# A change to a kernel

A Trainium2 kernel in Tile for eight cores. Each change is traced through the code before it is run; then its result is given, and at the end why.

## The inputs

From the reference program:

~~~python
kernel_name = 'mk_cond_seq_d1_seqx_r4_b30a02'
~~~

The reference program's inputs, by name, type and shape, before any split over the cores:

~~~text
x: bfloat16 [2, 1024, 256]
cond_1024: bfloat16 [2, 256]
L0_cond_norm1_w: bfloat16 [256]
L0_cond_film1_w: bfloat16 [256, 512]
L0_cond_film1_b: bfloat16 [512]
L0_cond_q_w: bfloat16 [256, 256]
L0_cond_q_b: bfloat16 [256]
L0_cond_k_w: bfloat16 [256, 256]
L0_cond_k_b: bfloat16 [256]
L0_cond_v_w: bfloat16 [256, 256]
L0_cond_v_b: bfloat16 [256]
L0_cond_proj_w: bfloat16 [256, 256]
L0_cond_proj_b: bfloat16 [256]
L0_cond_norm2_w: bfloat16 [256]
L0_cond_film2_w: bfloat16 [256, 512]
L0_cond_film2_b: bfloat16 [512]
L0_cond_mlp_w1: bfloat16 [256, 1024]
L0_cond_mlp_b1: bfloat16 [1024]
L0_cond_mlp_w2: bfloat16 [1024, 256]
L0_cond_mlp_b2: bfloat16 [256]
~~~

## The kernel

This version passes the check below.

~~~python
from concourse import bass, mybir
from concourse.libnrt import (
    PhysicalAddress,
    get_dma_mask_from_physical,
    logical_to_physical_core_id,
)
from concourse.masks import make_identity
F32 = mybir.dt.float32
BF16 = mybir.dt.bfloat16
ACT = mybir.ActivationFunctionType
ALU = mybir.AluOpType
AX = mybir.AxisListType
PRE = "L0_cond_"
def input_shard_spec():
    return {"x": ("core_a", None, None), "cond_1024": ("core_a", None)}
def kernel(tc, ins, outs):
    nc = tc.nc
    out = outs[0]
    x = ins["x"]
    w = {k[len(PRE):]: v for k, v in ins.items() if k.startswith(PRE)}
    cond = ins["cond_1024"]
    with (
        tc.sbuf_pool(name="const", bufs=1) as cp,
        tc.sbuf_pool(name="work", bufs=2) as wp,
        tc.psum_pool(name="ps", bufs=4) as ps,
        tc.psum_pool(name="acc", bufs=2) as pacc,
    ):
        vec = cp.tile([26, 128], BF16, name="vec")
        own = cp.tile([128, 2, 256], BF16, name="own")
        xr = cp.tile([128, 8, 256], BF16, name="xr")
        wt = {}
        for name, cols in (("q_w", 256), ("k_w", 256), ("v_w", 256), ("proj_w", 256),
                           ("film1_w", 512), ("film2_w", 512), ("mlp_w1", 1024)):
            wt[name] = cp.tile([128, 2, cols], BF16, name=name)
        w2 = cp.tile([128, 8, 256], BF16, name="w2")
        brow = cp.tile([1, 2, 256], BF16, name="brow")
        def rows(ap, n):
            return ap[:].rearrange("(r c) -> r c", r=n)
        def wload(eng, name):
            eng.dma_start(out=wt[name][:], in_=w[name][:, :].rearrange("(k p) c -> p k c", p=128))
        pid = nc.sync.partition_id()
        nc.sync.dma_start(
            out=own[:],
            in_=x[0, bass.ds((pid % 4) * 256, 256), :].rearrange("(p t) d -> p t d", t=2),
        )
        nc.scalar.dma_start(out=vec[24:26, :], in_=cond[0, :].rearrange("(r c) -> r c", r=2))
        wload(nc.scalar, "film1_w")
        nc.gpsimd.dma_start(out=vec[0:2, :], in_=rows(w["norm1_w"], 2))
        nc.gpsimd.dma_start(out=vec[2:6, :], in_=rows(w["film1_b"], 4))
        nc.gpsimd.dma_start(out=vec[6:8, :], in_=rows(w["q_b"], 2))
        wload(nc.sync, "q_w")
        wload(nc.sync, "k_w")
        xv = x[0].rearrange("(p t) d -> p t d", t=8)
        nc.sync.dma_start(out=xr[:], in_=xv)
        nc.gpsimd.dma_start(out=vec[8:10, :], in_=rows(w["v_b"], 2))
        nc.gpsimd.dma_start(out=vec[10:12, :], in_=rows(w["norm2_w"], 2))
        nc.gpsimd.dma_start(out=vec[12:16, :], in_=rows(w["film2_b"], 4))
        nc.gpsimd.dma_start(out=vec[16:24, :], in_=rows(w["mlp_b1"], 8))
        wload(nc.sync, "v_w")
        wload(nc.sync, "proj_w")
        wload(nc.scalar, "film2_w")
        nc.gpsimd.dma_start(out=brow[:, 0, :], in_=w["proj_b"][:].unsqueeze(0))
        nc.gpsimd.dma_start(out=brow[:, 1, :], in_=w["mlp_b2"][:].unsqueeze(0))
        wload(nc.sync, "mlp_w1")
        nc.sync.dma_start(out=w2[:], in_=w["mlp_w2"][:, :].rearrange("(k p) c -> p k c", p=128))
        ident = cp.tile([128, 128], BF16, name="ident")
        make_identity(nc, ident[:])
        ones = cp.tile([1, 128], BF16, name="ones")
        nc.vector.memset(ones[:], 1.0)
        mhalf = cp.tile([128, 8], F32, name="mhalf")
        nc.vector.memset(mhalf[:], -0.5)
        def transpose(dst_ps, src):
            nc.tensor.transpose(dst_ps, src, ident[: src.shape[0], : src.shape[0]])
        def rstd(dst, ss):
            n = ss.shape[1]
            t = wp.tile([128, n], F32, name="rst")
            nc.vector.tensor_scalar(t[:], ss, 1.0 / 256, 1e-6, op0=ALU.mult, op1=ALU.add)
            nc.gpsimd.tensor_tensor(out=dst, in0=t[:], in1=mhalf[:, :n], op=ALU.pow)
        vps = ps.tile([128, 26], BF16, name="vps", tag="ps")
        transpose(vps[:], vec[:])
        vc = cp.tile([128, 26], F32, name="vc")
        nc.vector.tensor_copy(vc[:], vps[:])
        condc = cp.tile([128, 2], BF16, name="condc")
        nc.vector.tensor_copy(condc[:], vps[:, 24:26])
        def film(fw, b0, nw0, tag):
            fps = ps.tile([128, 4], F32, name="fps", tag="ps")
            for c in range(4):
                for k in range(2):
                    nc.tensor.matmul(fps[:, c:c + 1], lhsT=fw[:, k, c * 128:(c + 1) * 128],
                                     rhs=condc[:, k:k + 1], start=(k == 0), stop=(k == 1))
            ss = cp.tile([128, 4], F32, name="ss" + tag)
            nc.vector.tensor_tensor(out=ss[:], in0=fps[:], in1=vc[:, b0:b0 + 4], op=ALU.add)
            a = cp.tile([128, 2], F32, name="a" + tag)
            nc.vector.scalar_tensor_tensor(out=a[:], in0=ss[:, 0:2], scalar=1.0,
                                           in1=vc[:, nw0:nw0 + 2], op0=ALU.add, op1=ALU.mult)
            return a, ss[:, 2:4]
        a1, s1 = film(wt["film1_w"], 2, 0, "1")
        s1b = cp.tile([128, 2], BF16, name="s1b")
        nc.vector.tensor_copy(s1b[:], s1)
        a1s = cp.tile([128, 2], F32, name="a1s")
        nc.vector.tensor_scalar(a1s[:], a1[:], 1.0 / 16, None, op0=ALU.mult)
        a2, s2 = film(wt["film2_w"], 12, 10, "2")
        def wT(name):
            t = cp.tile([128, 2, 256], BF16, name=name + "T")
            for k in range(2):
                p = ps.tile([128, 256], BF16, name="wtp", tag="ps")
                for j in range(2):
                    transpose(p[:, j * 128:(j + 1) * 128], wt[name][:, j, k * 128:(k + 1) * 128])
                nc.vector.tensor_copy(t[:, k, :], p[:])
            return t
        wqT = wT("q_w")
        wkT = wT("k_w")
        wvT = wT("v_w")
        G = cp.tile([128, 2, 256], BF16, name="G")
        wvp = cp.tile([128, 2, 256], BF16, name="wvp")
        for dst, l, r in ((G, wqT, wkT), (wvp, wvT, wt["proj_w"])):
            for d in range(2):
                p = ps.tile([128, 256], F32, name="gps", tag="ps")
                for j in range(2):
                    nc.tensor.matmul(p[:], lhsT=l[:, j, d * 128:(d + 1) * 128], rhs=r[:, j, :],
                                     start=(j == 0), stop=(j == 1))
                nc.vector.tensor_scalar(dst[:, d, :], p[:], a1[:, d:d + 1], None, op0=ALU.mult)
        def col_mm(lhs, rhs, add, tag):
            p = ps.tile([128, 2], F32, name="cps", tag="ps")
            for m in range(2):
                for k in range(2):
                    nc.tensor.matmul(p[:, m:m + 1], lhsT=lhs[:, k, m * 128:(m + 1) * 128],
                                     rhs=rhs[:, k:k + 1], start=(k == 0), stop=(k == 1))
            c = cp.tile([128, 2], BF16, name=tag)
            nc.vector.tensor_tensor(out=c[:], in0=p[:], in1=add, op=ALU.add)
            return c
        cq = col_mm(wt["q_w"], s1b, vc[:, 6:8], "cq")
        cv = col_mm(wt["v_w"], s1b, vc[:, 8:10], "cv")
        gps = ps.tile([128, 2], F32, name="cps", tag="ps")
        for m in range(2):
            for k in range(2):
                nc.tensor.matmul(gps[:, m:m + 1], lhsT=wkT[:, k, m * 128:(m + 1) * 128],
                                 rhs=cq[:, k:k + 1], start=(k == 0), stop=(k == 1))
        gcol = cp.tile([128, 2], F32, name="gcol")
        nc.vector.tensor_tensor(out=gcol[:], in0=gps[:], in1=a1s[:], op=ALU.mult)
        def normed(dst, src, n, tag):
            ss = cp.tile([128, n], F32, name="ssq" + tag)
            junk = wp.tile([128, 256], BF16, name="junk")
            for t in range(n):
                nc.vector.tensor_tensor_reduce(out=junk[:], in0=src[:, t, :], in1=src[:, t, :],
                                               scale=1.0, scalar=0.0, op0=ALU.mult, op1=ALU.add,
                                               accum_out=ss[:, t:t + 1])
            r = cp.tile([128, n], F32, name="r" + tag)
            rstd(r[:], ss[:])
            for t in range(n):
                nc.vector.tensor_scalar(dst[:, t, :], src[:, t, :], r[:, t:t + 1], None, op0=ALU.mult)
        xo = cp.tile([128, 2, 256], BF16, name="xo")
        normed(xo, own, 2, "o")
        xoT = cp.tile([128, 2, 256], BF16, name="xoT")
        for d in range(2):
            p = ps.tile([128, 256], BF16, name="xop", tag="ps")
            for t in range(2):
                transpose(p[:, t * 128:(t + 1) * 128], xo[:, t, d * 128:(d + 1) * 128])
            nc.vector.tensor_copy(xoT[:, d, :], p[:])
        PT = cp.tile([128, 2, 256], BF16, name="PT")
        for e in range(2):
            p = ps.tile([128, 256], F32, name="ptp", tag="ps")
            for d in range(2):
                nc.tensor.matmul(p[:], lhsT=G[:, d, e * 128:(e + 1) * 128], rhs=xoT[:, d, :],
                                 start=(d == 0), stop=(d == 1))
            nc.vector.tensor_scalar(PT[:, e, :], p[:], a1s[:, e:e + 1], gcol[:, e:e + 1],
                                    op0=ALU.mult, op1=ALU.add)
        xn = cp.tile([128, 8, 256], BF16, name="xn")
        normed(xn, xr, 8, "k")
        xnT = cp.tile([128, 2, 1024], BF16, name="xnT")
        for t in range(8):
            p = ps.tile([128, 2, 128], BF16, name="xnp", tag="ps")
            for d in range(2):
                transpose(p[:, d, :], xn[:, t, d * 128:(d + 1) * 128])
            nc.scalar.copy(xnT[:, :, t * 128:(t + 1) * 128], p[:])
        cvb = cp.tile([128, 2, 128], BF16, name="cvb")
        nc.vector.tensor_copy(cvb[:], cv[:].unsqueeze(2).to_broadcast([128, 2, 128]))
        cyp = ps.tile([128, 256], F32, name="cyp", tag="ps")
        for k in range(2):
            nc.tensor.matmul(cyp[:], lhsT=cvb[:, k, :], rhs=wt["proj_w"][:, k, :], start=(k == 0), stop=False)
        nc.tensor.matmul(cyp[:], lhsT=ones[:], rhs=brow[:, 0, :], start=False, stop=True)
        xres = cp.tile([128, 2, 256], F32, name="xres")
        for t in range(2):
            nc.vector.tensor_tensor(out=xres[:, t, :], in0=cyp[:], in1=own[:, t, :], op=ALU.add)
        AT = cp.tile([128, 8, 256], BF16, name="AT")
        rL = cp.tile([128, 2], F32, name="rL")
        for t in range(2):
            sp = pacc.tile([128, 1024], F32, name="sp", tag="acc")
            for h in range(2):
                for e in range(2):
                    nc.tensor.matmul(sp[:, h * 512:(h + 1) * 512], lhsT=PT[:, e, t * 128:(t + 1) * 128],
                                     rhs=xnT[:, e, h * 512:(h + 1) * 512], start=(e == 0), stop=(e == 1))
            mx = wp.tile([128, 1], F32, name="mx")
            nc.vector.tensor_reduce(out=mx[:], in_=sp[:], axis=AX.X, op=ALU.max, negate=True)
            A = wp.tile([128, 8, 128], BF16, name="A")
            L = wp.tile([128, 1], F32, name="L")
            nc.scalar.activation(out=A[:], in_=sp[:].rearrange("p (a b) -> p a b", a=8), func=ACT.Exp, bias=mx[:], accum_out=L[:])
            nc.vector.reciprocal(rL[:, t:t + 1], L[:])
            for h in range(2):
                p = ps.tile([128, 4, 128], BF16, name="atp", tag="ps")
                for j in range(4):
                    transpose(p[:, j, :], A[:, h * 4 + j, :])
                nc.vector.tensor_copy(AT[:, h * 4:h * 4 + 4, t * 128:(t + 1) * 128], p[:])
        UT = cp.tile([128, 2, 256], BF16, name="UT")
        for e in range(2):
            p = ps.tile([128, 256], F32, name="utp", tag="ps")
            for m in range(8):
                nc.tensor.matmul(p[:], lhsT=xn[:, m, e * 128:(e + 1) * 128], rhs=AT[:, m, :],
                                 start=(m == 0), stop=(m == 7))
            nc.vector.tensor_copy(UT[:, e, :], p[:])
        x1 = cp.tile([128, 2, 256], F32, name="x1")
        h2T = cp.tile([128, 2, 256], BF16, name="h2T")
        for t in range(2):
            p = ps.tile([128, 256], F32, name="yp", tag="ps")
            for e in range(2):
                nc.tensor.matmul(p[:], lhsT=UT[:, e, t * 128:(t + 1) * 128], rhs=wvp[:, e, :],
                                 start=(e == 0), stop=(e == 1))
            nc.vector.scalar_tensor_tensor(out=x1[:, t, :], in0=p[:], scalar=rL[:, t:t + 1], in1=xres[:, t, :],
                                           op0=ALU.mult, op1=ALU.add)
            junk = wp.tile([128, 256], BF16, name="junk2")
            ss = wp.tile([128, 1], F32, name="ss2")
            nc.scalar.activation(out=junk[:], in_=x1[:, t, :], func=ACT.Square, accum_out=ss[:])
            r2 = wp.tile([128, 1], F32, name="r2")
            rstd(r2[:], ss[:])
            x2 = wp.tile([128, 256], BF16, name="x2")
            nc.vector.tensor_scalar(x2[:], x1[:, t, :], r2[:], None, op0=ALU.mult)
            p2 = ps.tile([128, 2, 128], BF16, name="x2p", tag="ps")
            for d in range(2):
                transpose(p2[:, d, :], x2[:, d * 128:(d + 1) * 128])
                nc.vector.tensor_scalar(h2T[:, d, t * 128:(t + 1) * 128], p2[:, d, :], a2[:, d:d + 1], s2[:, d:d + 1],
                                        op0=ALU.mult, op1=ALU.add)
        g = cp.tile([128, 8, 256], BF16, name="g")
        for j in range(8):
            p = ps.tile([128, 256], F32, name="m1p", tag="ps")
            for d in range(2):
                nc.tensor.matmul(p[:], lhsT=wt["mlp_w1"][:, d, j * 128:(j + 1) * 128], rhs=h2T[:, d, :],
                                 start=(d == 0), stop=(d == 1))
            nc.scalar.activation(out=g[:, j, :], in_=p[:], func=ACT.Gelu, bias=vc[:, 16 + j:17 + j])
        res = cp.tile([128, 2, 256], BF16, name="res")
        for t in range(2):
            p = pacc.tile([128, 256], F32, name="m2p", tag="acc")
            nc.tensor.matmul(p[:], lhsT=ones[:], rhs=brow[:, 1, :], start=True, stop=False)
            for j in range(8):
                nc.tensor.matmul(p[:], lhsT=g[:, j, t * 128:(t + 1) * 128], rhs=w2[:, j, :],
                                 start=False, stop=(j == 7))
            nc.vector.tensor_tensor(out=res[:, t, :], in0=p[:], in1=x1[:, t, :], op=ALU.add)
        every = cp.tile([128, 7, 2, 256], BF16, name="every")
        oflat = out[:, :, :].rearrange("b n d -> (b n) d").rearrange("(r p t) d -> p r t d", p=128, t=2)
        with tc.collective(replica_groups=[list(range(8))], shared_outs=[every[:]], sems=1) as cc:
            for arm in tc.SwitchCoreId([mybir.EngineType.Pool, mybir.EngineType.SP], n=128):
                rank = arm.logical % 8
                if rank == 0:
                    cc.wait_entry_barrier(synchronizes=[every[:]])
                    inc = 0
                    for r in range(1, 8):
                        src = logical_to_physical_core_id(arm.logical + r)
                        inc += get_dma_mask_from_physical(src, arm.pa.phys).bit_count()
                    nc.sync.dma_start(out=oflat[:, 0], in_=res[:])
                    cc.wait_inc(cc.sems[0], inc, acquire=[every[:]])
                    nc.sync.dma_start(out=oflat[:, 1:8], in_=every[:])
                else:
                    root = PhysicalAddress.from_phys(logical_to_physical_core_id(arm.logical - rank))
                    cc.remote_dma(every[:, rank - 1], res[:], remote_sem=cc.sems[0], pid=root.pnc,
                                  routing_id=root.rid,
                                  dma_engine_mask=get_dma_mask_from_physical(arm.pa.phys, root.phys))
~~~

## The check

Each version is built for the chip and then run in the instruction-level simulator with its race detector on. The run must end, and the outputs must be finite and agree with the reference within bounds. A version can fail by a data race, a semaphore race, a deadlock, NaN or inf, wrong values, a read of memory that it has not written, or a refusal by the build. The simulator fills memory that was never written with NaN and refuses most reads of bytes that still belong to an earlier tile. Tile gives a tile its slot at its first write; tiles of one tag take their slots in the order in which the code first writes them, while other ready work may be reordered; a deadlock over slots is found when the kernel is built.

## Change 1, to the kernel above

~~~diff
--- before.py
+++ after.py
@@ -10,6 +10,7 @@
 ACT = mybir.ActivationFunctionType
 ALU = mybir.AluOpType
 AX = mybir.AxisListType
+ENG = mybir.EngineType
 PRE = "L0_cond_"
 def input_shard_spec():
     return {"x": ("core_a", None, None), "cond_1024": ("core_a", None)}
@@ -21,11 +22,33 @@
     cond = ins["cond_1024"]
     with (
         tc.sbuf_pool(name="const", bufs=1) as cp,
-        tc.sbuf_pool(name="work", bufs=2) as wp,
-        tc.psum_pool(name="ps", bufs=4) as ps,
-        tc.psum_pool(name="acc", bufs=2) as pacc,
+        tc.sbuf_pool(name="junk", bufs=6) as jp,
+        tc.psum_pool(name="pss", bufs=3) as pss,
+        tc.psum_pool(name="psu", bufs=2) as psu,
+        tc.psum_pool(name="psm", bufs=3) as psm,
+        tc.manual_schedule(),
     ):
-        vec = cp.tile([26, 128], BF16, name="vec")
+        every = cp.tile([128, 2, 7, 256], BF16, name="every")
+        groups = [list(range(8))]
+        ident = cp.tile([128, 128], BF16, name="ident")
+        make_identity(nc, ident[:])
+        wz = cp.tile([128, 512], BF16, name="wz")
+        nc.vector.memset(wz[:], 0.0)
+        ones = cp.tile([1, 128], BF16, name="ones")
+        nc.vector.memset(ones[:], 1.0)
+        epsb = cp.tile([128, 1], F32, name="epsb")
+        nc.vector.memset(epsb[:], 1e-6)
+        lnw = cp.tile([128, 1], F32, name="lnw")
+        nc.scalar.activation(out=lnw[:], in_=epsb[:], func=ACT.Ln)
+        def warm(n, cols=512):
+            for _ in range(n):
+                p = psu.tile([128, 512], F32, name="wp", tag="u")
+                nc.tensor.matmul(p[:, :cols], lhsT=wz[:, :128], rhs=wz[:, :cols], start=True, stop=True)
+        condr = cp.tile([2, 128], BF16, name="condr")
+        vecA = cp.tile([8, 128], BF16, name="vecA")
+        vecB = cp.tile([8, 128], BF16, name="vecB")
+        b1r = cp.tile([4, 2, 128], BF16, name="b1r")
+        brow = cp.tile([1, 2, 256], BF16, name="brow")
         own = cp.tile([128, 2, 256], BF16, name="own")
         xr = cp.tile([128, 8, 256], BF16, name="xr")
         wt = {}
@@ -33,221 +56,282 @@
                            ("film1_w", 512), ("film2_w", 512), ("mlp_w1", 1024)):
             wt[name] = cp.tile([128, 2, cols], BF16, name=name)
         w2 = cp.tile([128, 8, 256], BF16, name="w2")
-        brow = cp.tile([1, 2, 256], BF16, name="brow")
         def rows(ap, n):
             return ap[:].rearrange("(r c) -> r c", r=n)
         def wload(eng, name):
             eng.dma_start(out=wt[name][:], in_=w[name][:, :].rearrange("(k p) c -> p k c", p=128))
-        pid = nc.sync.partition_id()
-        nc.sync.dma_start(
+        xv = x[0].rearrange("(p t) d -> p t d", t=8)
+        def xload(eng, c):
+            eng.dma_start(out=xr[:, 2 * c:2 * c + 2, :], in_=xv[:, 2 * c:2 * c + 2, :])
+        pid = nc.scalar.partition_id()
+        nc.scalar.dma_start(
             out=own[:],
             in_=x[0, bass.ds((pid % 4) * 256, 256), :].rearrange("(p t) d -> p t d", t=2),
         )
-        nc.scalar.dma_start(out=vec[24:26, :], in_=cond[0, :].rearrange("(r c) -> r c", r=2))
-        wload(nc.scalar, "film1_w")
-        nc.gpsimd.dma_start(out=vec[0:2, :], in_=rows(w["norm1_w"], 2))
-        nc.gpsimd.dma_start(out=vec[2:6, :], in_=rows(w["film1_b"], 4))
-        nc.gpsimd.dma_start(out=vec[6:8, :], in_=rows(w["q_b"], 2))
+        nc.scalar.dma_start(out=vecA[0:2, :], in_=rows(w["norm1_w"], 2))
+        nc.scalar.dma_start(out=vecA[2:6, :], in_=rows(w["film1_b"], 4))
+        nc.scalar.dma_start(out=vecA[6:8, :], in_=rows(w["q_b"], 2))
+        nc.sync.dma_start(out=condr[:], in_=cond[0, :].rearrange("(r c) -> r c", r=2))
         wload(nc.sync, "q_w")
         wload(nc.sync, "k_w")
-        xv = x[0].rearrange("(p t) d -> p t d", t=8)
-        nc.sync.dma_start(out=xr[:], in_=xv)
-        nc.gpsimd.dma_start(out=vec[8:10, :], in_=rows(w["v_b"], 2))
-        nc.gpsimd.dma_start(out=vec[10:12, :], in_=rows(w["norm2_w"], 2))
-        nc.gpsimd.dma_start(out=vec[12:16, :], in_=rows(w["film2_b"], 4))
-        nc.gpsimd.dma_start(out=vec[16:24, :], in_=rows(w["mlp_b1"], 8))
+        wload(nc.sync, "film1_w")
+        for c in range(2):
+            xload(nc.sync, c)
         wload(nc.sync, "v_w")
         wload(nc.sync, "proj_w")
-        wload(nc.scalar, "film2_w")
-        nc.gpsimd.dma_start(out=brow[:, 0, :], in_=w["proj_b"][:].unsqueeze(0))
-        nc.gpsimd.dma_start(out=brow[:, 1, :], in_=w["mlp_b2"][:].unsqueeze(0))
+        for c in range(2, 4):
+            xload(nc.sync, c)
+        wload(nc.sync, "film2_w")
         wload(nc.sync, "mlp_w1")
         nc.sync.dma_start(out=w2[:], in_=w["mlp_w2"][:, :].rearrange("(k p) c -> p k c", p=128))
-        ident = cp.tile([128, 128], BF16, name="ident")
-        make_identity(nc, ident[:])
-        ones = cp.tile([1, 128], BF16, name="ones")
-        nc.vector.memset(ones[:], 1.0)
-        mhalf = cp.tile([128, 8], F32, name="mhalf")
-        nc.vector.memset(mhalf[:], -0.5)
-        def transpose(dst_ps, src):
-            nc.tensor.transpose(dst_ps, src, ident[: src.shape[0], : src.shape[0]])
-        def rstd(dst, ss):
-            n = ss.shape[1]
-            t = wp.tile([128, n], F32, name="rst")
-            nc.vector.tensor_scalar(t[:], ss, 1.0 / 256, 1e-6, op0=ALU.mult, op1=ALU.add)
-            nc.gpsimd.tensor_tensor(out=dst, in0=t[:], in1=mhalf[:, :n], op=ALU.pow)
-        vps = ps.tile([128, 26], BF16, name="vps", tag="ps")
-        transpose(vps[:], vec[:])
-        vc = cp.tile([128, 26], F32, name="vc")
-        nc.vector.tensor_copy(vc[:], vps[:])
-        condc = cp.tile([128, 2], BF16, name="condc")
-        nc.vector.tensor_copy(condc[:], vps[:, 24:26])
-        def film(fw, b0, nw0, tag):
-            fps = ps.tile([128, 4], F32, name="fps", tag="ps")
-            for c in range(4):
+        with tc.collective(replica_groups=groups, shared_outs=[every[:]], sems=2) as cc:
+            nc.gpsimd.dma_start(out=vecB[0:2, :], in_=rows(w["v_b"], 2))
+            nc.gpsimd.dma_start(out=vecB[2:4, :], in_=rows(w["norm2_w"], 2))
+            nc.gpsimd.dma_start(out=vecB[4:8, :], in_=rows(w["film2_b"], 4))
+            nc.gpsimd.dma_start(out=brow[:, 0, :], in_=w["proj_b"][:].unsqueeze(0))
+            nc.gpsimd.dma_start(out=b1r[:], in_=w["mlp_b1"][:].rearrange("(i k p) -> k i p", i=2, k=4))
+            nc.gpsimd.dma_start(out=brow[:, 1, :], in_=w["mlp_b2"][:].unsqueeze(0))
+            def transpose(dst_ps, src):
+                nc.tensor.transpose(dst_ps, src, ident[: src.shape[0], : src.shape[0]])
+            def columns(src, n, name):
+                p = psm.tile([128, n], BF16, name="colp", tag="m")
+                transpose(p[:], src[:])
+                c = cp.tile([128, n], F32, name=name)
+                nc.vector.tensor_copy(c[:], p[:])
+                return c
+            def wT(name, engine):
+                p = psm.tile([128, 2, 256], BF16, name="wtp", tag="m")
                 for k in range(2):
-                    nc.tensor.matmul(fps[:, c:c + 1], lhsT=fw[:, k, c * 128:(c + 1) * 128],
-                                     rhs=condc[:, k:k + 1], start=(k == 0), stop=(k == 1))
-            ss = cp.tile([128, 4], F32, name="ss" + tag)
-            nc.vector.tensor_tensor(out=ss[:], in0=fps[:], in1=vc[:, b0:b0 + 4], op=ALU.add)
-            a = cp.tile([128, 2], F32, name="a" + tag)
-            nc.vector.scalar_tensor_tensor(out=a[:], in0=ss[:, 0:2], scalar=1.0,
-                                           in1=vc[:, nw0:nw0 + 2], op0=ALU.add, op1=ALU.mult)
-            return a, ss[:, 2:4]
-        a1, s1 = film(wt["film1_w"], 2, 0, "1")
-        s1b = cp.tile([128, 2], BF16, name="s1b")
-        nc.vector.tensor_copy(s1b[:], s1)
-        a1s = cp.tile([128, 2], F32, name="a1s")
-        nc.vector.tensor_scalar(a1s[:], a1[:], 1.0 / 16, None, op0=ALU.mult)
-        a2, s2 = film(wt["film2_w"], 12, 10, "2")
-        def wT(name):
-            t = cp.tile([128, 2, 256], BF16, name=name + "T")
+                    for j in range(2):
+                        transpose(p[:, k, j * 128:(j + 1) * 128], wt[name][:, j, k * 128:(k + 1) * 128])
+                t = cp.tile([128, 2, 256], BF16, name=name + "T")
+                engine(t[:], p[:])
+                return t
+            def merge(l, r):
+                p = psm.tile([128, 2, 256], F32, name="gps", tag="m")
+                for d in range(2):
+                    for j in range(2):
+                        nc.tensor.matmul(p[:, d, :], lhsT=l[:, j, d * 128:(d + 1) * 128], rhs=r[:, j, :],
+                                         start=(d == 0 and j == 0), stop=(j == 1), skip_group_check=True)
+                return p
+            def film(fw, condc, bias, nw, tag):
+                fps = psm.tile([128, 4], F32, name="fps", tag="m")
+                for c in range(4):
+                    for k in range(2):
+                        nc.tensor.matmul(fps[:, c:c + 1], lhsT=fw[:, k, c * 128:(c + 1) * 128],
+                                         rhs=condc[:, k:k + 1], start=(k == 0), stop=(k == 1))
+                ss = cp.tile([128, 4], F32, name="fss" + tag)
+                nc.vector.tensor_tensor(out=ss[:], in0=fps[:], in1=bias, op=ALU.add)
+                a = cp.tile([128, 2], F32, name="a" + tag)
+                nc.vector.scalar_tensor_tensor(out=a[:], in0=ss[:, 0:2], scalar=1.0, in1=nw,
+                                               op0=ALU.add, op1=ALU.mult)
+                return a, ss[:, 2:4]
+            def matvec(lhs, rhs):
+                p = psm.tile([128, 2], F32, name="cps", tag="m")
+                for m in range(2):
+                    for k in range(2):
+                        nc.tensor.matmul(p[:, m:m + 1], lhsT=lhs[:, k, m * 128:(m + 1) * 128],
+                                         rhs=rhs[:, k:k + 1], start=(k == 0), stop=(k == 1))
+                return p
+            def sumsq_dve(dst, src):
+                j = jp.tile([128, 256], BF16, name="jd", tag="jd")
+                nc.vector.tensor_tensor_reduce(out=j[:], in0=src, in1=src, scale=1.0, scalar=0.0,
+                                               op0=ALU.mult, op1=ALU.add, accum_out=dst)
+            def sumsq_act(dst, src):
+                j = jp.tile([128, 256], BF16, name="ja", tag="ja")
+                nc.scalar.activation(out=j[:], in_=src, func=ACT.Square, accum_out=dst)
+            def ln_ms(dst, ss):
+                nc.scalar.activation(out=dst, in_=ss, func=ACT.Ln, scale=1.0 / 256, bias=epsb[:])
+            xT = cp.tile([128, 2, 8, 128], BF16, name="xT")
+            def xtrans(c, copy):
+                p = psm.tile([128, 2, 2, 128], BF16, name="xtp", tag="m")
+                for d in range(2):
+                    for t in range(2):
+                        transpose(p[:, d, t, :], xr[:, 2 * c + t, d * 128:(d + 1) * 128])
+                copy(xT[:, :, 2 * c:2 * c + 2, :], p[:])
+            warm(5)
+            cps = psm.tile([128, 2], BF16, name="condp", tag="m")
+            transpose(cps[:], condr[:])
+            condc = cp.tile([128, 2], BF16, name="condc")
+            nc.vector.tensor_copy(condc[:], cps[:])
+            wqT = wT("q_w", nc.vector.tensor_copy)
+            wkT = wT("k_w", nc.vector.tensor_copy)
+            warm(1)
+            ssq = cp.tile([128, 10], F32, name="ssq")
+            lnv = cp.tile([128, 10], F32, name="lnv")
+            rr = cp.tile([128, 10], F32, name="rr")
+            gp = merge(wqT, wkT)
+            G = cp.tile([128, 2, 256], BF16, name="G")
+            nc.scalar.copy(G[:], gp[:])
+            warm(1)
+            sumsq_dve(ssq[:, 8:9], own[:, 0, :])
+            sumsq_act(ssq[:, 9:10], own[:, 1, :])
+            ln_ms(lnv[:, 8:10], ssq[:, 8:10])
+            nc.scalar.activation(out=rr[:, 8:10], in_=lnv[:, 8:10], func=ACT.Exp, scale=-0.5)
+            vcA = columns(vecA, 8, "vcA")
+            a1, s1 = film(wt["film1_w"], condc, vcA[:, 2:6], vcA[:, 0:2], "1")
+            a1s = cp.tile([128, 2], F32, name="a1s")
+            nc.vector.tensor_scalar(a1s[:], a1[:], 1.0 / 16, None, op0=ALU.mult)
+            bqc = cp.tile([128, 2], BF16, name="bqc")
+            nc.vector.tensor_copy(bqc[:], vcA[:, 6:8])
+            gk = matvec(wkT, bqc)
+            gcol = cp.tile([128, 2], F32, name="gcol")
+            nc.vector.tensor_tensor(out=gcol[:], in0=gk[:], in1=a1s[:], op=ALU.mult)
+            xo = cp.tile([128, 2, 256], BF16, name="xo")
+            for t in range(2):
+                nc.vector.tensor_scalar(xo[:, t, :], own[:, t, :], rr[:, 8 + t:9 + t], None, op0=ALU.mult)
+            hop = psm.tile([128, 2, 2, 128], BF16, name="hop", tag="m")
+            for d in range(2):
+                for t in range(2):
+                    transpose(hop[:, d, t, :], xo[:, t, d * 128:(d + 1) * 128])
+            hT = cp.tile([128, 2, 256], BF16, name="hT")
+            nc.vector.tensor_scalar(hT[:, 0, :], hop[:, 0, :, :], a1[:, 0:1], s1[:, 0:1], op0=ALU.mult, op1=ALU.add)
+            nc.scalar.activation(out=hT[:, 1, :], in_=hop[:, 1, :, :].rearrange("p a b -> p (a b)"),
+                                 func=ACT.Identity, scale=a1[:, 1:2], bias=s1[:, 1:2])
+            xtrans(0, nc.vector.tensor_copy)
+            PT = cp.tile([128, 2, 256], BF16, name="PT")
+            pps = []
+            for e in range(2):
+                p = pss.tile([128, 256], F32, name="ptp", tag="s")
+                for d in range(2):
+                    nc.tensor.matmul(p[:], lhsT=G[:, d, e * 128:(e + 1) * 128], rhs=hT[:, d, :],
+                                     start=(d == 0), stop=(d == 1))
+                pps.append(p)
+            nc.scalar.activation(out=PT[:, 0, :], in_=pps[0][:], func=ACT.Identity,
+                                 scale=a1s[:, 0:1], bias=gcol[:, 0:1])
+            nc.vector.tensor_scalar(PT[:, 1, :], pps[1][:], a1s[:, 1:2], gcol[:, 1:2],
+                                    op0=ALU.mult, op1=ALU.add)
+            for t in range(3):
+                sumsq_act(ssq[:, t:t + 1], xr[:, t, :])
+            sumsq_dve(ssq[:, 3:4], xr[:, 3, :])
+            lnr = cp.tile([128, 8], F32, name="lnr")
+            ir = cp.tile([128, 8], BF16, name="ir")
+            def key_scales(lo, hi):
+                ln_ms(lnv[:, lo:hi], ssq[:, lo:hi])
+                nc.scalar.activation(out=rr[:, lo:hi], in_=lnv[:, lo:hi], func=ACT.Exp, scale=-0.5)
+                nc.scalar.activation(out=ir[:, lo:hi], in_=lnv[:, lo:hi], func=ACT.Exp, scale=0.5)
+                nc.vector.tensor_scalar(lnr[:, lo:hi], lnv[:, lo:hi], -0.5, None, op0=ALU.mult)
+            key_scales(0, 4)
+            xtrans(1, nc.vector.tensor_copy)
+            AT = cp.tile([128, 8, 256], BF16, name="AT")
+            ups = [psu.tile([128, 256], F32, name="ups", tag="u") for e in range(2)]
+            def scores(t):
+                p = pss.tile([128, 256], F32, name="sp", tag="s")
+                for e in range(2):
+                    nc.tensor.matmul(p[:], lhsT=xT[:, e, t, :], rhs=PT[:, e, :], start=(e == 0), stop=(e == 1))
+                nc.scalar.activation(out=AT[:, t, :], in_=p[:], func=ACT.Exp, scale=rr[:, t:t + 1], bias=lnr[:, t:t + 1])
+            def values(t):
+                for e in range(2):
+                    nc.tensor.matmul(ups[e][:], lhsT=xr[:, t, e * 128:(e + 1) * 128], rhs=AT[:, t, :],
+                                     start=(t == 0), stop=(t == 7))
+            for t in range(4, 8):
+                sumsq_dve(ssq[:, t:t + 1], xr[:, t, :])
+            scores(0)
+            scores(1)
+            xtrans(2, nc.vector.tensor_copy)
+            scores(2)
+            key_scales(4, 8)
+            values(0)
+            xtrans(3, nc.vector.tensor_copy)
+            scores(3)
+            values(1)
+            scores(4)
+            values(2)
+            scores(5)
+            values(3)
+            wvT = wT("v_w", nc.vector.tensor_copy)
+            scores(6)
+            values(4)
+            vcB = columns(vecB, 8, "vcB")
+            s1b = cp.tile([128, 2], BF16, name="s1b")
+            nc.vector.tensor_copy(s1b[:], s1)
+            scores(7)
+            wvpp = merge(wvT, wt["proj_w"])
+            wvp = cp.tile([128, 2, 256], BF16, name="wvp")
+            for d in range(2):
+                nc.vector.tensor_scalar(wvp[:, d, :], wvpp[:, d, :], a1[:, d:d + 1], None, op0=ALU.mult)
+            values(5)
+            cvp = matvec(wt["v_w"], s1b)
+            cv = cp.tile([128, 2], F32, name="cv")
+            nc.vector.tensor_tensor(out=cv[:], in0=cvp[:], in1=vcB[:, 0:2], op=ALU.add)
+            cvb = cp.tile([128, 2, 128], BF16, name="cvb")
+            nc.vector.tensor_copy(cvb[:], cv[:].unsqueeze(2).to_broadcast([128, 2, 128]))
+            values(6)
+            a2, s2 = film(wt["film2_w"], condc, vcB[:, 4:8], vcB[:, 2:4], "2")
+            values(7)
+            lps = psm.tile([128, 2], F32, name="lps", tag="m")
+            for t in range(2):
+                for m in range(8):
+                    nc.tensor.matmul(lps[:, t:t + 1], lhsT=AT[:, m, t * 128:(t + 1) * 128], rhs=ir[:, m:m + 1],
+                                     start=(m == 0), stop=(m == 7))
+            cyp = psm.tile([128, 256], F32, name="cyp", tag="m")
             for k in range(2):
-                p = ps.tile([128, 256], BF16, name="wtp", tag="ps")
-                for j in range(2):
-                    transpose(p[:, j * 128:(j + 1) * 128], wt[name][:, j, k * 128:(k + 1) * 128])
-                nc.vector.tensor_copy(t[:, k, :], p[:])
-            return t
-        wqT = wT("q_w")
-        wkT = wT("k_w")
-        wvT = wT("v_w")
-        G = cp.tile([128, 2, 256], BF16, name="G")
-        wvp = cp.tile([128, 2, 256], BF16, name="wvp")
-        for dst, l, r in ((G, wqT, wkT), (wvp, wvT, wt["proj_w"])):
-            for d in range(2):
-                p = ps.tile([128, 256], F32, name="gps", tag="ps")
-                for j in range(2):
-                    nc.tensor.matmul(p[:], lhsT=l[:, j, d * 128:(d + 1) * 128], rhs=r[:, j, :],
-                                     start=(j == 0), stop=(j == 1))
-                nc.vector.tensor_scalar(dst[:, d, :], p[:], a1[:, d:d + 1], None, op0=ALU.mult)
-        def col_mm(lhs, rhs, add, tag):
-            p = ps.tile([128, 2], F32, name="cps", tag="ps")
-            for m in range(2):
-                for k in range(2):
-                    nc.tensor.matmul(p[:, m:m + 1], lhsT=lhs[:, k, m * 128:(m + 1) * 128],
-                                     rhs=rhs[:, k:k + 1], start=(k == 0), stop=(k == 1))
-            c = cp.tile([128, 2], BF16, name=tag)
-            nc.vector.tensor_tensor(out=c[:], in0=p[:], in1=add, op=ALU.add)
-            return c
-        cq = col_mm(wt["q_w"], s1b, vc[:, 6:8], "cq")
-        cv = col_mm(wt["v_w"], s1b, vc[:, 8:10], "cv")
-        gps = ps.tile([128, 2], F32, name="cps", tag="ps")
-        for m in range(2):
-            for k in range(2):
-                nc.tensor.matmul(gps[:, m:m + 1], lhsT=wkT[:, k, m * 128:(m + 1) * 128],
-                                 rhs=cq[:, k:k + 1], start=(k == 0), stop=(k == 1))
-        gcol = cp.tile([128, 2], F32, name="gcol")
-        nc.vector.tensor_tensor(out=gcol[:], in0=gps[:], in1=a1s[:], op=ALU.mult)
-        def normed(dst, src, n, tag):
-            ss = cp.tile([128, n], F32, name="ssq" + tag)
-            junk = wp.tile([128, 256], BF16, name="junk")
-            for t in range(n):
-                nc.vector.tensor_tensor_reduce(out=junk[:], in0=src[:, t, :], in1=src[:, t, :],
-                                               scale=1.0, scalar=0.0, op0=ALU.mult, op1=ALU.add,
-                                               accum_out=ss[:, t:t + 1])
-            r = cp.tile([128, n], F32, name="r" + tag)
-            rstd(r[:], ss[:])
-            for t in range(n):
-                nc.vector.tensor_scalar(dst[:, t, :], src[:, t, :], r[:, t:t + 1], None, op0=ALU.mult)
-        xo = cp.tile([128, 2, 256], BF16, name="xo")
-        normed(xo, own, 2, "o")
-        xoT = cp.tile([128, 2, 256], BF16, name="xoT")
-        for d in range(2):
-            p = ps.tile([128, 256], BF16, name="xop", tag="ps")
-            for t in range(2):
-                transpose(p[:, t * 128:(t + 1) * 128], xo[:, t, d * 128:(d + 1) * 128])
-            nc.vector.tensor_copy(xoT[:, d, :], p[:])
-        PT = cp.tile([128, 2, 256], BF16, name="PT")
-        for e in range(2):
-            p = ps.tile([128, 256], F32, name="ptp", tag="ps")
-            for d in range(2):
-                nc.tensor.matmul(p[:], lhsT=G[:, d, e * 128:(e + 1) * 128], rhs=xoT[:, d, :],
-                                 start=(d == 0), stop=(d == 1))
-            nc.vector.tensor_scalar(PT[:, e, :], p[:], a1s[:, e:e + 1], gcol[:, e:e + 1],
-                                    op0=ALU.mult, op1=ALU.add)
-        xn = cp.tile([128, 8, 256], BF16, name="xn")
-        normed(xn, xr, 8, "k")
-        xnT = cp.tile([128, 2, 1024], BF16, name="xnT")
-        for t in range(8):
-            p = ps.tile([128, 2, 128], BF16, name="xnp", tag="ps")
-            for d in range(2):
-                transpose(p[:, d, :], xn[:, t, d * 128:(d + 1) * 128])
-            nc.scalar.copy(xnT[:, :, t * 128:(t + 1) * 128], p[:])
-        cvb = cp.tile([128, 2, 128], BF16, name="cvb")
-        nc.vector.tensor_copy(cvb[:], cv[:].unsqueeze(2).to_broadcast([128, 2, 128]))
-        cyp = ps.tile([128, 256], F32, name="cyp", tag="ps")
-        for k in range(2):
-            nc.tensor.matmul(cyp[:], lhsT=cvb[:, k, :], rhs=wt["proj_w"][:, k, :], start=(k == 0), stop=False)
-        nc.tensor.matmul(cyp[:], lhsT=ones[:], rhs=brow[:, 0, :], start=False, stop=True)
-        xres = cp.tile([128, 2, 256], F32, name="xres")
-        for t in range(2):
-            nc.vector.tensor_tensor(out=xres[:, t, :], in0=cyp[:], in1=own[:, t, :], op=ALU.add)
-        AT = cp.tile([128, 8, 256], BF16, name="AT")
-        rL = cp.tile([128, 2], F32, name="rL")
-        for t in range(2):
-            sp = pacc.tile([128, 1024], F32, name="sp", tag="acc")
-            for h in range(2):
+                nc.tensor.matmul(cyp[:], lhsT=cvb[:, k, :], rhs=wt["proj_w"][:, k, :], start=(k == 0), stop=False)
+            nc.tensor.matmul(cyp[:], lhsT=ones[:], rhs=brow[:, 0, :], start=False, stop=True)
+            UT = cp.tile([128, 2, 256], BF16, name="UT")
+            nc.scalar.copy(UT[:, 0, :], ups[0][:])
+            nc.vector.tensor_copy(UT[:, 1, :], ups[1][:])
+            rL = cp.tile([128, 2], F32, name="rL")
+            nc.vector.reciprocal(rL[:], lps[:])
+            xres = cp.tile([128, 2, 256], F32, name="xres")
+            for t in range(2):
+                nc.vector.tensor_tensor(out=xres[:, t, :], in0=cyp[:], in1=own[:, t, :], op=ALU.add)
+            x1 = cp.tile([128, 2, 256], F32, name="x1")
+            h2T = cp.tile([128, 2, 2, 128], BF16, name="h2T")
+            ss2 = cp.tile([128, 2], F32, name="ss2")
+            ln2 = cp.tile([128, 2], F32, name="ln2")
+            r2 = cp.tile([128, 2], F32, name="r2")
+            x2 = cp.tile([128, 2, 256], BF16, name="x2")
+            yps = []
+            for t in range(2):
+                p = psm.tile([128, 256], F32, name="yp", tag="m")
                 for e in range(2):
-                    nc.tensor.matmul(sp[:, h * 512:(h + 1) * 512], lhsT=PT[:, e, t * 128:(t + 1) * 128],
-                                     rhs=xnT[:, e, h * 512:(h + 1) * 512], start=(e == 0), stop=(e == 1))
-            mx = wp.tile([128, 1], F32, name="mx")
-            nc.vector.tensor_reduce(out=mx[:], in_=sp[:], axis=AX.X, op=ALU.max, negate=True)
-            A = wp.tile([128, 8, 128], BF16, name="A")
-            L = wp.tile([128, 1], F32, name="L")
-            nc.scalar.activation(out=A[:], in_=sp[:].rearrange("p (a b) -> p a b", a=8), func=ACT.Exp, bias=mx[:], accum_out=L[:])
-            nc.vector.reciprocal(rL[:, t:t + 1], L[:])
-            for h in range(2):
-                p = ps.tile([128, 4, 128], BF16, name="atp", tag="ps")
+                    nc.tensor.matmul(p[:], lhsT=UT[:, e, t * 128:(t + 1) * 128], rhs=wvp[:, e, :],
+                                     start=(e == 0), stop=(e == 1))
+                yps.append(p)
+            for t in range(2):
+                nc.vector.scalar_tensor_tensor(out=x1[:, t, :], in0=yps[t][:], scalar=rL[:, t:t + 1], in1=xres[:, t, :],
+                                               op0=ALU.mult, op1=ALU.add)
+                sumsq_act(ss2[:, t:t + 1], x1[:, t, :])
+                ln_ms(ln2[:, t:t + 1], ss2[:, t:t + 1])
+                nc.scalar.activation(out=r2[:, t:t + 1], in_=ln2[:, t:t + 1], func=ACT.Exp, scale=-0.5)
+            ind = cp.tile([4, 4, 128], BF16, name="ind")
+            nc.vector.tensor_copy(ind[:], ident[0:4, 0:4].unsqueeze(2).to_broadcast([4, 4, 128]))
+            g = cp.tile([128, 8, 2, 128], BF16, name="g")
+            res = cp.tile([128, 2, 256], BF16, name="res")
+            def norm2(t):
+                nc.vector.tensor_scalar(x2[:, t, :], x1[:, t, :], r2[:, t:t + 1], None, op0=ALU.mult)
+                p = psm.tile([128, 2, 128], BF16, name="x2p", tag="m")
+                for d in range(2):
+                    transpose(p[:, d, :], x2[:, t, d * 128:(d + 1) * 128])
+                for d in range(2):
+                    nc.vector.tensor_scalar(h2T[:, d, t, :], p[:, d, :], a2[:, d:d + 1], s2[:, d:d + 1],
+                                            op0=ALU.mult, op1=ALU.add)
+            def up(t, i):
+                p = pss.tile([128, 4, 128], F32, name="m1p", tag="s")
+                nc.tensor.matmul(p[:], lhsT=b1r[:, i, :], rhs=ind[:], start=True, stop=False, skip_group_check=True)
                 for j in range(4):
-                    transpose(p[:, j, :], A[:, h * 4 + j, :])
-                nc.vector.tensor_copy(AT[:, h * 4:h * 4 + 4, t * 128:(t + 1) * 128], p[:])
-        UT = cp.tile([128, 2, 256], BF16, name="UT")
-        for e in range(2):
-            p = ps.tile([128, 256], F32, name="utp", tag="ps")
-            for m in range(8):
-                nc.tensor.matmul(p[:], lhsT=xn[:, m, e * 128:(e + 1) * 128], rhs=AT[:, m, :],
-                                 start=(m == 0), stop=(m == 7))
-            nc.vector.tensor_copy(UT[:, e, :], p[:])
-        x1 = cp.tile([128, 2, 256], F32, name="x1")
-        h2T = cp.tile([128, 2, 256], BF16, name="h2T")
-        for t in range(2):
-            p = ps.tile([128, 256], F32, name="yp", tag="ps")
-            for e in range(2):
-                nc.tensor.matmul(p[:], lhsT=UT[:, e, t * 128:(t + 1) * 128], rhs=wvp[:, e, :],
-                                 start=(e == 0), stop=(e == 1))
-            nc.vector.scalar_tensor_tensor(out=x1[:, t, :], in0=p[:], scalar=rL[:, t:t + 1], in1=xres[:, t, :],
-                                           op0=ALU.mult, op1=ALU.add)
-            junk = wp.tile([128, 256], BF16, name="junk2")
-            ss = wp.tile([128, 1], F32, name="ss2")
-            nc.scalar.activation(out=junk[:], in_=x1[:, t, :], func=ACT.Square, accum_out=ss[:])
-            r2 = wp.tile([128, 1], F32, name="r2")
-            rstd(r2[:], ss[:])
-            x2 = wp.tile([128, 256], BF16, name="x2")
-            nc.vector.tensor_scalar(x2[:], x1[:, t, :], r2[:], None, op0=ALU.mult)
-            p2 = ps.tile([128, 2, 128], BF16, name="x2p", tag="ps")
-            for d in range(2):
-                transpose(p2[:, d, :], x2[:, d * 128:(d + 1) * 128])
-                nc.vector.tensor_scalar(h2T[:, d, t * 128:(t + 1) * 128], p2[:, d, :], a2[:, d:d + 1], s2[:, d:d + 1],
-                                        op0=ALU.mult, op1=ALU.add)
-        g = cp.tile([128, 8, 256], BF16, name="g")
-        for j in range(8):
-            p = ps.tile([128, 256], F32, name="m1p", tag="ps")
-            for d in range(2):
-                nc.tensor.matmul(p[:], lhsT=wt["mlp_w1"][:, d, j * 128:(j + 1) * 128], rhs=h2T[:, d, :],
-                                 start=(d == 0), stop=(d == 1))
-            nc.scalar.activation(out=g[:, j, :], in_=p[:], func=ACT.Gelu, bias=vc[:, 16 + j:17 + j])
-        res = cp.tile([128, 2, 256], BF16, name="res")
-        for t in range(2):
-            p = pacc.tile([128, 256], F32, name="m2p", tag="acc")
-            nc.tensor.matmul(p[:], lhsT=ones[:], rhs=brow[:, 1, :], start=True, stop=False)
-            for j in range(8):
-                nc.tensor.matmul(p[:], lhsT=g[:, j, t * 128:(t + 1) * 128], rhs=w2[:, j, :],
-                                 start=False, stop=(j == 7))
-            nc.vector.tensor_tensor(out=res[:, t, :], in0=p[:], in1=x1[:, t, :], op=ALU.add)
-        every = cp.tile([128, 7, 2, 256], BF16, name="every")
-        oflat = out[:, :, :].rearrange("b n d -> (b n) d").rearrange("(r p t) d -> p r t d", p=128, t=2)
-        with tc.collective(replica_groups=[list(range(8))], shared_outs=[every[:]], sems=1) as cc:
-            for arm in tc.SwitchCoreId([mybir.EngineType.Pool, mybir.EngineType.SP], n=128):
+                    for d in range(2):
+                        c = (i * 4 + j) * 128
+                        nc.tensor.matmul(p[:, j, :], lhsT=wt["mlp_w1"][:, d, c:c + 128], rhs=h2T[:, d, t, :],
+                                         start=False, stop=(d == 1), skip_group_check=True)
+                nc.scalar.activation(out=g[:, 4 * i:4 * i + 4, t, :], in_=p[:], func=ACT.Gelu)
+            def down(t):
+                p = psu.tile([128, 256], F32, name="m2p", tag="u")
+                nc.tensor.matmul(p[:], lhsT=ones[:], rhs=brow[:, 1, :], start=True, stop=False)
+                for j in range(8):
+                    nc.tensor.matmul(p[:], lhsT=g[:, j, t, :], rhs=w2[:, j, :], start=False, stop=(j == 7))
+                nc.vector.tensor_tensor(out=res[:, t, :], in0=p[:], in1=x1[:, t, :], op=ALU.add)
+            norm2(0)
+            up(0, 0)
+            norm2(1)
+            up(0, 1)
+            up(1, 0)
+            up(1, 1)
+            down(0)
+            down(1)
+            oflat = out[:, :, :].rearrange("b n d -> (b n) d").rearrange("(r p t) d -> p t r d", p=128, t=2)
+            for arm in tc.SwitchCoreId([ENG.Pool, ENG.SP], n=128):
                 rank = arm.logical % 8
                 if rank == 0:
                     cc.wait_entry_barrier(synchronizes=[every[:]])
@@ -255,11 +339,13 @@
                     for r in range(1, 8):
                         src = logical_to_physical_core_id(arm.logical + r)
                         inc += get_dma_mask_from_physical(src, arm.pa.phys).bit_count()
-                    nc.sync.dma_start(out=oflat[:, 0], in_=res[:])
-                    cc.wait_inc(cc.sems[0], inc, acquire=[every[:]])
-                    nc.sync.dma_start(out=oflat[:, 1:8], in_=every[:])
+                    for t in range(2):
+                        nc.sync.dma_start(out=oflat[:, t, 0], in_=res[:, t, :])
+                        cc.wait_inc(cc.sems[t], inc, acquire=[every[:, t]])
+                        nc.sync.dma_start(out=oflat[:, t, 1:8], in_=every[:, t])
                 else:
                     root = PhysicalAddress.from_phys(logical_to_physical_core_id(arm.logical - rank))
-                    cc.remote_dma(every[:, rank - 1], res[:], remote_sem=cc.sems[0], pid=root.pnc,
-                                  routing_id=root.rid,
-                                  dma_engine_mask=get_dma_mask_from_physical(arm.pa.phys, root.phys))
+                    mask = get_dma_mask_from_physical(arm.pa.phys, root.phys)
+                    for t in range(2):
+                        cc.remote_dma(every[:, t, rank - 1], res[:, t, :], remote_sem=cc.sems[t], pid=root.pnc,
+                                      routing_id=root.rid, dma_engine_mask=mask)
~~~

### Trace

1. The diff, in order:
   - An alias `ENG`.
   - Pools: `work`, `ps` (4) and `acc` (2 × 2 banks) become `junk` (6), `pss` (3, tag `s`), `psu` (2, tag `u`) and `psm` (3, tag `m`), plus `tc.manual_schedule()`.
   - `every` becomes [128, 2, 7, 256]. `wz`, `epsb` and `lnw` are new.
   - `vec` splits into `condr`, `vecA`, `vecB` and `b1r`, with loads spread over three queues. `xr` loads in four chunks, and `own` moves to the ACT queue.
   - The collective opens early, with `sems=2`.
   - Attention becomes transposed scores with no max. RMS uses Ln and Exp in place of pow.
   - The MLP bias goes through a matmul, and up/down run per half `t`.
   - The gather runs per half, on `cc.sems[t]`.

2. PSUM space. `gps` and `m1p` are 2 × 256 × 4 and 4 × 128 × 4 = 2048 bytes, one bank each. Everything else is smaller, so 3 + 2 + 3 = 8 banks, exactly the 8 that exist. No matmul output crosses a bank.

3. Tag `m` under fixed order: can a first write wait on a release that comes later in the code?
   - First writes: condp, wtp q, wtp k, gps, colp, fps, cps, hop, xtp0, xtp1, xtp2, xtp3, wtp v, colp, gps, cps, fps, lps, cyp, yp0, yp1, x2p0, x2p1.
   - First trips: gps (4th) needs condp, whose reader `condc` stands before it. hop (8th) needs colp, read by `vcA`.
   - Middle: xtp2 (11th) needs hop, read by the two `hT` writes before it. xtp3 needs xtp0, already copied.
   - End: yp0 needs the second fps, read in `film`. yp1 needs lps, read by `nc.vector.reciprocal(rL[:], lps[:])` above it. x2p0 needs cyp, read by `xres` above. x2p1 needs yp0, read by the `x1` line above.
   - Every release precedes its successor in code.

4. Tags `u` and `s`. Seven warm tiles have a writer and no reader, so they retire. `ups[0]` and `ups[1]` get their slots at `values(0)`, after all warm tiles, and hold both until the two `UT` copies. m2p comes later. For `s`, ptp0 and ptp1 are both live, sp0 takes the third slot, sp1 follows ptp0 (read by `PT`), sp3 follows sp0 (read by its Exp), and m1p follows the last scores.

5. Does the interleaving of queues close a cycle around `key_scales(4, 8)`? DVE's `lnr[:, 4:8]` waits for ACT's Ln, which stands behind ACT's Exp of `scores(2)`. That needs PE's `scores(2)`, behind the transposes of `xtrans(2)`, whose slot was freed by `hT`. It also needs `xT` chunk 1, copied by DVE before the sums for 4..7. `scores(4)` then needs chunk 2, copied earlier. The code order is itself a valid serial order, so no cycle arises.

6. Accumulation bits. `merge` starts only at `(d == 0 and j == 0)`. The Trainium skill's PSUM page says that a first matmul clears the bits of its whole bank and quadrants, so d=1, j=0 finds clear bits and overwrites, and j=1 adds. In `up`, the bias matmul writes all 512 columns with start, so each later matmul adds to its 128 columns. In `film`, `matvec` and `lps` a column is finished before the next start, whose clearing leaves data alone. The two `ups` groups stay open together, but in two slots and therefore two banks.

7. Could two engines meet in one bank? `hop` is read by DVE (d=0) and ACT (d=1). A read against a read does collide on the chip in one bank and quadrant. Both operands are one tile, and Tile orders two engines on one bank within a tensor, so the second read waits. `pps[0]`/`pps[1]` and `ups[0]`/`ups[1]` sit in different banks.

8. Query side. `wqT[j, i]` = Wq[i, j], so G = Wq Wkᵀ. `hT` = a1·xo + s1 now carries s1, so `gcol` needs only Wk·bq, which `matvec(wkT, bqc)` gives, times a1/16. The old code scaled G by a1 and put s1 into `cq`; the algebra is the same. The constant per query from k's shift cancels in softmax in both.

9. Key side. With r = exp(-½ ln(ms + eps)), `AT` = exp(r·score + ln r) = r·exp(s).
   - `values` uses raw `xr`, so r·x is the normed key.
   - The denominator sums `AT` times `ir` = 1/r.
   - Layout at t=0, 3 and 7: column p of `xT` and partition p of `rr[:, t]`, `xr[:, t]` and `ir[:, t]` are key 8p+t alike.
   - `lps[:, t]` gives the query columns t·128..t·128+127 of `AT` on partitions, matching `yps[t]`.

   Removing the max risks overflow only for scores beyond about 88. RMS-normed rows with the 1/16 factor make this improbable, though the weight scale is not printed.

10. First writers.
    - `rr[:, 8:10]` comes from `ssq[:, 8]` (DVE) and `ssq[:, 9]` (ACT), both written above. `ssq` 0..2 are ACT, 3 is DVE and 4..7 DVE, all before their `key_scales`.
    - `lnr` 0:4 and 4:8 are both written before scores 0 and 4.
    - `vecA` rows are 0:2, 2:6 and 6:8, all eight. `vecB` rows are 0:2, 2:4 and 4:8, all eight. `vcB[:, 4:8]` and `[:, 2:4]` match film2_b and norm2_w.
    - `xr` chunks 0 to 3 cover t = 0..7.

11. MLP. `b1r[k, i, p]` = b1[(4i+k)·128+p] and `ind[k, j, q]` is 1 at k=j, so column block j receives bias block 4i+j. That matches c = (4i+j)·128: i=0, j=0 gives 0, and i=1, j=3 gives 896. `g[:, 4i:4i+4, t, :]` is [128, 4, 128], as is the input. `down(t)` reads j = 0..7 of half t, written by `up(t, 0)` and `up(t, 1)` before it.

12. Operand legality. GpSimd now touches no new compute operand, and no DMA touches PSUM. Matmul operands are bf16 pairs with N ≤ 512. bf16 transposes into PSUM have even counts (2, 8, 128), so the pairs are aligned. `hT[:, 0, :]` is [128, 256] from [128, 2, 128] on DVE: equal element counts and 3-D at most, but a shape check in the builder cannot be excluded. The ACT twin flattens its view.

13. Gather. Rank 0 waits on `sems[t]` for `inc`, the sum of seven mask counts. Each sender issues one DMA per t to `sems[t]` over the mask whose count rank 0 summed, so increments for half 1 cannot fill half 0's wait. `every[:, t, rank-1]` for ranks 1 to 7 fills slots 0 to 6, and rank 0 reads `every[:, t]` [128, 7, 256] into `oflat[:, t, 1:8]`, same shape. Late half-1 writes land in other bytes than the half-0 read. Each send reads `res[:, t, :]`, written by `down(t)`. `wait_entry_barrier` still precedes the waits. How the collective behaves when it opens early is not printed; no other line touches `every` before the arms.

14. Weighing. No fault was found. Residual doubts are the DVE shape mismatch (H), the dropped max (E or F) and the early collective. The riskiest new access is the half-wise read of `every[:, t]`, closed by `cc.wait_inc(cc.sems[t], inc, acquire=[every[:, t]])`. A pass is expected.

Verdict before the run: it passes the check (chance of passing: 83 in 100).

### Result

The version passed the check.

## Why change 1 passed

A near version deadlocked:

~~~text
concourse.bass_interp.DeadlockException: Deadlock detected!
Tile ss2_440 (needed by I-452, InstActivation from kernel.py::142) is waiting for a slot of tag 'ss2' (without tag= or offset=, a tile's tag is its name) of pool 'const' (bufs=1); all of that tag's slots are held by ss2_403.
If the tiles on a line above must be live at the same time, raise bufs= for their tag or give some of them another tag.
Core 0, ins I-453, InstActivation from kernel.py::144 deadlocked waiting for instruction I-452, InstActivation from kernel.py::142 to complete in instruction I-453
[cut]
~~~

From that version to this one:

~~~diff
--- before.py
+++ after.py
@@ -121,5 +121,5 @@
                         nc.tensor.matmul(fps[:, c:c + 1], lhsT=fw[:, k, c * 128:(c + 1) * 128],
                                          rhs=condc[:, k:k + 1], start=(k == 0), stop=(k == 1))
-                ss = cp.tile([128, 4], F32, name="ss" + tag)
+                ss = cp.tile([128, 4], F32, name="fss" + tag)
                 nc.vector.tensor_tensor(out=ss[:], in0=fps[:], in1=bias, op=ALU.add)
                 a = cp.tile([128, 2], F32, name="a" + tag)
~~~

The near version broke on tile names. `const` has `bufs=1`, and a tile without `tag=` uses its name as its tag, so two tiles of one name share one slot.

`film` builds its name as `"fss" + tag` and is called with `"1"` and `"2"`, which gives `fss1` and `fss2`. The second-norm statistics use `name="ss2"`. All three names differ, so each has its own slot.

The near version wrote `name="ss" + tag`, so its second `film` call also made an `ss2`. That tile's columns 2 and 3 are returned as `s2`, which `norm2` reads only later. Before that, `sumsq_act(ss2[:, t:t + 1], x1[:, t, :])` must write the other `ss2`, and `ln_ms` and the Exp lead from it to `r2`, which `norm2` also needs. The holder cannot be released until work behind the waiting tile has run.

The message names this: `ss2_440` waits for tag `ss2` of pool `const` (bufs=1), held by `ss2_403`. Counted from the diff's hunk at line 121, `kernel.py::142` is the activation in `sumsq_act` and `kernel.py::144` the one in `ln_ms`, so `ss2_440` is the norm tile. The only other tile of that name in the near version is the one from the second `film` call, so that is `ss2_403`. The rule comes from the message.

The PSUM tags are safe because each release precedes its successor in code.

On a chip. No chip run of this version is shown, and a pass in the simulator leaves that open.

The trace in hindsight. The forecast was right. Steps 3 to 5 close slots and order for the three PSUM tags. No step looked at the `const` pool, where a name is a tag with one slot; that risk stayed unexamined, though the printed `"fss" + tag` beside `name="ss2"` shows it.

Step 2 is false in one sentence: "Everything else is smaller" misses the warm tile `wp`, [128, 512] in F32, which also takes 512 × 4 = 2048 bytes, a full bank. It still fits one bank, so the total of 8 banks stands.

The run settles the doubts of step 12 on the `hT` operand shape, of step 9 on the dropped max for these inputs, and of step 13 on the early collective in the simulator. Step 13 rested partly on unprinted collective code.

To carry over. When a kernel adds tiles to a pool with `bufs=1`, expand every computed name, such as a prefix plus an argument, and check that no other live tile of that pool has the same name.
